# A change to a kernel

A Trainium2 kernel in raw Bass. Each change is traced through the code before it is run; then its result is given, and at the end why.

## The inputs

From the reference program:

~~~python
kernel_name = 'mk_adj_resnorm_d2_adj_r2_d7da6c'
~~~

The reference program's inputs, by name, type and shape:

~~~text
x: float32 [128, 64, 384]
adj: float32 [128, 64, 64]
L0_gnn_wq: float32 [384, 384]
L0_gnn_bq: float32 [384]
L0_gnn_wk: float32 [384, 384]
L0_gnn_bk: float32 [384]
L0_gnn_wv: float32 [384, 384]
L0_gnn_bv: float32 [384]
L0_gnn_wo: float32 [384, 384]
L0_gnn_bo: float32 [384]
L0_gnn_w1: float32 [384, 1536]
L0_gnn_b1: float32 [1536]
L0_gnn_w2: float32 [1536, 384]
L0_gnn_b2: float32 [384]
L0_gnn_alpha1: float32 [384]
L0_gnn_gamma1: float32 [384]
L0_gnn_alpha2: float32 [384]
L0_gnn_gamma2: float32 [384]
L1_gnn_Wq: float32 [384, 384]
L1_gnn_Wk: float32 [384, 384]
L1_gnn_Wv: float32 [384, 384]
L1_gnn_bv: float32 [384]
L1_gnn_Wo: float32 [384, 384]
L1_gnn_bo: float32 [384]
~~~

## The kernel

This version passes the check below. Parts that the changes do not touch are left out, as marked.

~~~python
from contextlib import ExitStack
import concourse.bass as bass
from concourse import mybir
F32 = mybir.dt.float32
F32R = mybir.dt.float32r
ALU = mybir.AluOpType
ACT = mybir.ActivationFunctionType
AX_X = mybir.AxisListType.X
P = 128
GRAPHS, NODES, D = 128, 64, 384
TOKENS = GRAPHS * NODES
TILES = 2
GROUP = TILES * P
GB = GROUP // NODES
NG = TOKENS // GROUP
KT = D // P
H0, H1 = 8, 12
DH0, DH1 = D // H0, D // H1
F = 1536
FC = F // P
FP = FC // 2
RING = 3
# ... lines 23 to 25 left out
N_TURNED = TILES * P // 32
# ... lines 27 to 35 left out
BLOCKS1, SPAN1 = head_blocks(H1)
NB0, NB1 = len(BLOCKS0), len(BLOCKS1)
# ... lines 38 to 44 stand in the diff
    with ExitStack() as ctx:
        def sb(name, shape, dt=F32):
            return ctx.enter_context(nc.sbuf_tensor(name, shape, dt))
        bank = [ctx.enter_context(nc.psum_tensor(f"a_bank{i}", [P, 512], F32)) for i in range(8)]
# ... lines 49 to 52 left out
        W = {n: [sb(f"a_{n}_{s}", [P, tall[n], wide[n]], F32R) for s in ("hi", "lo")] for n in ("w1", "w2")}
# ... lines 54 to 56 left out
        rows = {n: sb(f"a_{n}", [P, D]) for n in ("bo", "alpha1", "gamma1", "b2", "alpha2", "gamma2")}
        bv = sb("a_bv", [P, D])
        mask = sb("a_mask", [P, NB0])
# ... lines 60 to 66 stand in the diff
                 ("z", TILES * D), ("blocks", TILES * D)]
# ... lines 68 to 74 stand in the diff
        q = v["q"].rearrange("p (k n) -> p k n", k=KT)
# ... lines 76 to 79 left out
        prob = v["p"].rearrange("p (t c) -> p t c", t=TILES)
# ... lines 81 to 89 stand in the diff
        ssq1, ssq2, ssq3 = (sb(f"a_ssq{i}", [P, TILES]) for i in (1, 2, 3))
# ... lines 91 to 97 stand in the diff
            sem(n) for n in ("p_stored", "pt_loaded", "ctx_stored", "ctxt_loaded", "x1_stored", "x1t_loaded"))
        v_swapped = [sem(f"v_swapped{t}") for t in range(TILES)]
        pairs_zeroed, ones_set = sem("pairs_zeroed"), sem("ones_set")
        qk_mm, v_mm, s_mm, pv_mm, o_mm, f1_mm, f2_mm = (
            sem(n) for n in ("qk_mm", "v_mm", "s_mm", "pv_mm", "o_mm", "f1_mm", "f2_mm"))
        w_hi, xt_hi, q_done, x1t_hi, silu_done, hid_hi, exp_done, pt_done, ctxt_hi, sq1_done, sq2_done, sq3_done = (
            sem(n) for n in ("w_hi", "xt_hi", "q_done", "x1t_hi", "silu_done", "hid_hi", "exp_done",
                             "pt_done", "ctxt_hi", "sq1_done", "sq2_done", "sq3_done"))
        w_lo, kbias_set, xt_lo, k_done, x1t_lo, v_done, hid_lo, biased, maxed, shifted, rden_done, ctx_done = (
            sem(n) for n in ("w_lo", "kbias_set", "xt_lo", "k_done", "x1t_lo", "v_done", "hid_lo", "biased", "maxed",
                             "shifted", "rden_done", "ctx_done"))
        ctxt_lo, y1_done, x1_scaled, x1_done, y2_done, z_scaled, z_done, mean_done, x2_done, res_done = (
            sem(n) for n in ("ctxt_lo", "y1_done", "x1_scaled", "x1_done", "y2_done", "z_scaled", "z_done",
                             "mean_done", "x2_done", "res_done"))
# ... lines 112 to 116 left out
        ms1_done, ms2_done, ms3_done = (sem(f"ms{i}_done") for i in (1, 2, 3))
        SLOT = KT * D
# ... lines 119 to 122 left out
        next_pieces = [(n, next_w[m], attn_W[n], 0, KT, start["k_blocks"] + i * SLOT)
# ... lines 124 to 130 stand in the diff
        w1_hi, w1_lo, w2_hi, w2_lo = (sem(n) for n in ("w1_hi", "w1_lo", "w2_hi", "w2_lo"))
        next_loaded = [sem(f"next_loaded{i}") for i in range(4)]
        next_hi, next_lo = sem("next_hi"), sem("next_lo")
# ... lines 134 to 144 left out
        def halves(piece, s):
# ... lines 146 to 152 stand in the diff
            def load_xt(g):
                wait(sp, xt_lo, g)
                sp.dma_start(xt_raw.rearrange("p (k n) -> p k n", k=KT), xT[g]).then_inc(xt_loaded, 16)
            def load_adj(g):
                wait(sp, biased, TILES * g)
                sp.dma_start(adj_in[:], adj[g]).then_inc(adj_loaded, 16)
            def load_x(g):
                wait(sp, y1_done, TILES * g)
                sp.dma_start(x_bo, x[g]).then_inc(x_loaded, 16)
# ... lines 162 to 169 left out
            def store_p(g, t):
                sp.wait_ge(p_turned, TILES * g + t + 1)
                for s in range(P // 32):
                    sp.dma_start(scratch["p"][s, t], prob[32 * s:32 * s + 32, t, :].rearrange("p (u c) -> p u c", u=4)).then_inc(
                        p_stored, 16)
# ... lines 175 to 184 left out
            def load_ctxt(g):
                sp.wait_ge(ctx_stored, 16 * N_TURNED * (g + 1))
                sp.dma_start(turned_raw, scratch["ctxt"]).then_inc(ctxt_loaded, 16)
            def store_x1(g, t):
                sp.wait_ge(x1_turned, TILES * g + t + 1)
                store_blocks(blocks, scratch["x1"], t, x1_stored)
            def load_x1t(g):
                sp.wait_ge(x1_stored, 16 * N_TURNED * (g + 1))
                sp.dma_start(turned_raw, scratch["x1t"]).then_inc(x1t_loaded, 16)
            def store_x2(g):
                sp.wait_ge(res_done, TILES * (g + 1))
                sp.dma_start(x2[g], z).then_inc(x2_stored, 16)
            def store_x2t(g):
                for t in range(TILES):
                    sp.wait_ge(z_turned, TILES * g + t + 1)
                    store_blocks(z_blocks, x2T[g], t, x2t_stored)
# ... lines 201 to 213 stand in the diff
                rows_of = w["w1"].rearrange("(m k i) c -> m i k c", k=KT, i=32)
                for m in range(4):
                    sp.dma_start(w1_slots[i % len(w1_slots)][32 * m:32 * m + 32],
                                 rows_of[m][:, :, 512 * i:512 * i + 512]).then_inc(w1_loaded[i % len(w1_slots)], 16)
            def load_w2(which):
                for i in which:
                    if i >= len(w2_slots):
                        sp.wait_ge(w2_lo, i - len(w2_slots) + 1)
                    sp.dma_start(w2_slots[i % len(w2_slots)], w["w2"][i * P:(i + 1) * P, :]).then_inc(
                        w2_loaded[i % len(w2_slots)], 16)
# ... lines 224 to 230 left out
            for dst, name in ((bq, "bq"), (bk, "bk"), (mask, "mask0")):
                sp.dma_start(dst[:], w[name]).then_inc(early_loaded, 16)
            load_piece(sp, pieces[WV], w_loaded[WV], by_block=False)
            load_row(bv, "bv", early_loaded)
            load_row(rows["bo"], "bo", early_loaded)
            load_adj(0)
            load_xt(1)
# ... lines 238 to 248 stand in the diff
                    sp.wait_ge(ones_set, 1)
# ... lines 250 to 255 left out
                if nxt:
# ... lines 257 to 276 stand in the diff
                if late:
# ... lines 278 to 290 stand in the diff
            step(2, late=False)
# ... lines 292 to 302 left out
        def _(pe):
# ... lines 304 to 308 left out
            def qk(g):
                pe.wait_ge(xt_lo, g + 1)
# ... lines 311 to 317 stand in the diff
                    for s, (n, m) in enumerate(QK[u]):
                        for k in range(KT):
                            r = mm3(A[u][:, s * GROUP:(s + 1) * GROUP],
                                    [W[n][j][:, k, m * P:(m + 1) * P] for j in range(2)],
                                    [xt[j][:, k, :] for j in range(2)], k == 0, k == KT - 1)
                    r.then_inc(qk_mm, 1)
            def values(g, t):
                if isinstance(g, int) and g == 0:
# ... lines 326 to 331 stand in the diff
                    r = mm3(V_BANK[t][:, 0:D], [xt[j][:, k, t * P:(t + 1) * P] for j in range(2)],
                            [W["wv"][j][:, k, :] for j in range(2)], k == 0, k == KT - 1)
                r.then_inc(v_mm, 1)
            def pv(g, t, new):
                pe.wait_ge(pt_done, TILES * g + t + 1)
                pe.wait_ge(v_swapped[t], 32 * (g + 1))
                pe.wait_ge(v_kept, TILES * g + t + 1)
                if t == 0:
# ... lines 340 to 345 stand in the diff
                    for s in range(2):
# ... lines 347 to 367 left out
            def attn_out(g, t, new):
                if isinstance(g, int) and g == 0:
                    pe.wait_ge(w_lo, WO + 1)
# ... lines 371 to 376 stand in the diff
                    r = mm3(OUT_BANK[t][:, 0:D], [ctx_t[j][:, k, t * P:(t + 1) * P] for j in range(2)],
                            [W["wo"][j][:, k, :] for j in range(2)], k == 0, k == KT - 1)
                r.then_inc(o_mm, 1)
            def ffn1(f, p, new):
                if p == 0:
                    if isinstance(f, int) and f == 0:
# ... lines 383 to 389 stand in the diff
                    m = 2 * p + s
                    for k in range(KT):
                        r = mm3(A[p % 3][:, s * GROUP:(s + 1) * GROUP],
# ... lines 393 to 408 left out
            def step(g, new=True, nxt=True, back=True, ffn=True):
# ... lines 410 to 412 left out
                        pv(b, t, new)
# ... lines 414 to 439 stand in the diff
            for t in range(TILES):
                values(0, t)
# ... lines 442 to 451 left out
        def _(act):
# ... lines 453 to 455 left out
            def w1_high(i):
                act.wait_ge(w1_loaded[i % len(w1_slots)], 64 * (i // len(w1_slots) + 1))
                act.activation(W["w1"][0][:, :, 512 * i:512 * i + 512], w1_slots[i % len(w1_slots)], ACT.Copy).then_inc(w1_hi, 1)
            def w2_high(which):
                for i in which:
                    act.wait_ge(w2_loaded[i % len(w2_slots)], 16 * (i // len(w2_slots) + 1))
                    act.activation(W["w2"][0][:, i, :], w2_slots[i % len(w2_slots)], ACT.Copy).then_inc(w2_hi, 1)
            def split_x(g):
                act.wait_ge(xt_loaded, 16 * (g + 1))
                wait(act, v_mm, TILES * g)
                act.activation(xt[0][:].rearrange("p k n -> p (k n)"), xt_raw, ACT.Copy).then_inc(xt_hi, 1)
            def take_q(g, u):
# ... lines 468 to 485 left out
            def exp(g, t):
# ... lines 487 to 489 left out
                dst = pt[:, t, :].rearrange("p (r q h j) -> p r h q j", r=2, q=2, j=32)
# ... lines 491 to 493 left out
            def take_pt(g, t):
# ... lines 495 to 499 left out
                r.then_inc(pt_done, 1)
            def ctxt_high(g):
                act.wait_ge(ctxt_loaded, 16 * (g + 1))
                wait(act, o_mm, TILES * g)
                act.activation(ctx_t[0][:].rearrange("p k (n j) -> p k n j", j=32),
                               turned_raw.rearrange("p (n k j) -> p k n j", k=KT, j=32), ACT.Copy).then_inc(ctxt_hi, 1)
            def x1t_high(g):
                act.wait_ge(x1t_loaded, 16 * (g + 1))
                wait(act, f1_mm, FP * g)
                act.activation(x1_t[0][:].rearrange("p k (n j) -> p k n j", j=32),
                               turned_raw.rearrange("p (n k j) -> p k n j", k=KT, j=32), ACT.Copy).then_inc(x1t_hi, 1)
            def hidden(f, p):
                act.wait_ge(f1_mm, FP * f + p + 1)
                if isinstance(f, int) and f == 0 and p == 0:
                    act.wait_ge(w2_lo, FC)
# ... lines 515 to 537 left out
            act.wait_ge(early_loaded, 16 * N_EARLY)
            act.wait_ge(kbias_set, 1)
# ... lines 540 to 555 stand in the diff
                        exp(g, t)
                if first:
# ... lines 558 to 584 stand in the diff
                    high(next_pieces[2], next_loaded[2], 64, next_hi)
                    high(next_pieces[3], next_loaded[3], 16, next_hi)
# ... lines 587 to 605 stand in the diff
            step(3)
            with act.Fori(4, NG - 1) as g:
                step(g)
            step(NG - 1, nxt=False)
# ... lines 610 to 613 left out
        def _(dve):
            def low(piece, hi, count, done):
                dve.wait_ge(hi, count)
                dve.tensor_tensor(halves(piece, 1), stage(piece),
                                  halves(piece, 0).bitcast(F32), ALU.subtract).then_inc(done, 1)
            def w2_low(which):
                for i in which:
                    dve.wait_ge(w2_hi, i + 1)
                    dve.tensor_tensor(W["w2"][1][:, i, :], w2_slots[i % len(w2_slots)], W["w2"][0][:, i, :].bitcast(F32),
                                      ALU.subtract).then_inc(w2_lo, 1)
            def split_x(g):
                dve.wait_ge(xt_hi, g + 1)
                dve.tensor_tensor(xt[1][:].rearrange("p k n -> p (k n)"), xt_raw,
                                  xt[0][:].bitcast(F32).rearrange("p k n -> p (k n)"), ALU.subtract).then_inc(xt_lo, 1)
            def take_k(g):
                dve.wait_ge(qk_mm, 3 * g + 1)
                wait(dve, s_mm, TILES * g)
                for k in (1, 2):
                    for b in range(*SPAN0[k][:2]):
                        r = dve.tensor_scalar(k_blocks[:, :, b, :],
                                              A[0][:, (k - 1) * GROUP:k * GROUP].rearrange("p (g n) -> p g n", g=GB),
                                              bk[:, k:k + 1], mask[:, b:b + 1], ALU.add, ALU.mult)
                r.then_inc(k_done, 1)
            def turned_low(dst, hi, done, n):
                dve.wait_ge(hi, n)
                dve.tensor_tensor(dst[1][:].rearrange("p k (n j) -> p k n j", j=32),
                                  turned_raw.rearrange("p (n k j) -> p k n j", k=KT, j=32),
                                  dst[0][:].bitcast(F32).rearrange("p k (n j) -> p k n j", j=32),
                                  ALU.subtract).then_inc(done, 1)
            def take_v(g, t):
                dve.wait_ge(v_mm, TILES * g + t + 1)
                wait(dve, v_swapped[t], 32 * g)
                wait(dve, v_kept, TILES * (g - 1) + t + 1)
                dve.tensor_tensor(v_by_head[:, t, :, :, 0:DH0],
                                  V_BANK[t][:, 0:D].rearrange("p (h r d) -> p h r d", r=2, d=DH0),
                                  bv[:].rearrange("p (h r d) -> p h r d", r=2, d=DH0), ALU.add).then_inc(v_done, 1)
            def hidden_low(f, p):
                dve.wait_ge(hid_hi, FP * f + p + 1)
                dve.tensor_tensor(hid[1][:, p % RING, :], silu[:, p % 2, :], hid[0][:, p % RING, :].bitcast(F32),
                                  ALU.subtract).then_inc(hid_lo, 1)
            def soften(g, t):
# ... lines 655 to 666 left out
                dve.tensor_tensor(s, s, smax[:, t, :].unsqueeze(2).broadcast_to([P, H0, NODES]),
                                  ALU.subtract).then_inc(shifted, 1)
            def turn_p(g, t):
                dve.wait_ge(exp_done, TILES * g + t + 1)
                dve.transpose(prob[:, t, :], pt[:, t, :]).then_inc(p_turned, 1)
            def take_ctx(g, t):
                o = PV_BANK[t][:, 0:2 * VE].rearrange("p (h c) -> p h c", c=VW)
                dve.wait_ge(pv_mm, TILES * g + t + 1)
                dve.reciprocal(rden[:, t, :], o[:, :, DH0]).then_inc(rden_done, 1)
                dve.wait_ge(rden_done, TILES * g + t + 1)
                if t == 0:
                    wait(dve, x1t_lo, g)
                dve.tensor_tensor(ctxt[:, t, :].rearrange("p (h c) -> p h c", h=H0), o[:, :, 0:DH0],
                                  rden[:, t, :].unsqueeze(2).broadcast_to([P, H0, DH0]), ALU.mult).then_inc(ctx_done, 1)
            def turn_ctx(g, t):
                dve.wait_ge(ctx_done, TILES * g + t + 1)
                if t == 0:
                    wait(dve, x1_stored, 16 * N_TURNED * g)
                dve.transpose(blocks[:, t, :], ctxt[:, t, :]).then_inc(ctx_turned, 1)
            def take_y1(g, t):
                dve.wait_ge(o_mm, TILES * g + t + 1)
                if t == 0:
                    dve.wait_ge(xbo_done, g + 1)
                wait(dve, x1b2_done, TILES * (g - 1) + t + 1)
                dve.tensor_tensor(x1[:, t, :], OUT_BANK[t][:, 0:D], x_bo[:, t, :], ALU.add).then_inc(y1_done, 1)
# ... lines 692 to 698 left out
                    dve.tensor_tensor(x1[:, t, :], x1[:, t, :], rows["gamma1"][:], ALU.add).then_inc(x1_done, 1)
# ... lines 700 to 704 left out
            def take_y2(f, t):
                dve.wait_ge(f2_mm, FP * (f + 1))
                dve.wait_ge(x1b2_done, TILES * f + t + 1)
                if t == 0:
                    wait(dve, x2_stored, 16 * f)
                dve.tensor_tensor(z[:, t, :], ACC[t][:, 0:D], x1_b2[:, t, :], ALU.add).then_inc(y2_done, 1)
# ... lines 711 to 723 left out
            def layer_norm(e, stored):
# ... lines 725 to 736 left out
                    dve.tensor_tensor(z[:, t, :], z[:, t, :], shared["bo"][:], ALU.add).then_inc(res_done, 1)
# ... lines 738 to 749 left out
            take_k(0)
# ... lines 751 to 759 stand in the diff
                    for t in range(TILES):
                        turn_ctx(b, t)
# ... lines 762 to 793 stand in the diff
                    for t in range(TILES):
# ... lines 795 to 824 stand in the diff
            step(3)
            with dve.Fori(4, NG - 1) as g:
                step(g)
            step(NG - 1, nxt=False)
# ... lines 829 to 832 left out
        def _(pool):
# ... lines 834 to 859 left out
            def add_b2(g):
                for t in range(TILES):
                    pool.wait_ge(x1_done, TILES * g + t + 1)
                    wait(pool, y2_done, TILES * (g - 1) + t + 1)
                    pool.tensor_tensor(x1_b2[:, t, :], x1[:, t, :], rows["b2"][:], ALU.add).then_inc(x1b2_done, 1)
# ... lines 865 to 868 left out
            for i in range(N_W1):
                w1_low(i)
# ... lines 871 to 876 stand in the diff
                    bias_x(b)
                if late:
                    root3(e)
                if back:
                    if not ffn:
                        pool.wait_ge(const_loaded, 16 * N_CONST)
# ... lines 883 to 903 left out
def layer1(nc, block, sem, x2, x2T, adj, out, shared, last, free):
# ... lines 905 to 907 left out
    with ExitStack() as ctx:
        def sb(name, shape, dt=F32):
            return ctx.enter_context(nc.sbuf_tensor(name, shape, dt))
        one = [ctx.enter_context(nc.psum_tensor(f"b_bank{i}", [P, 512], F32)) for i in range(4)]
        two = [ctx.enter_context(nc.psum_tensor(f"b_banks{i}", [P, 1024], F32)) for i in range(2)]
        QK_BANK = (1, 0, 2)
        V_BANK, PV_BANK, TURN_BANK = (3, 1), (2, 0), (3, 2)
# ... lines 915 to 927 stand in the diff
        ctxt = sb("b_ctx", [P, TILES, D])
        unused = sb("b_unused", [P, TILES, D])
        ctx_t = [sb(f"b_ctxt_{s}", [P, TILES, D], F32R) for s in ("hi", "lo")]
        smax, samax, rden = (sb(f"b_{n}", [P, TILES, H1]) for n in ("smax", "samax", "rden"))
# ... lines 932 to 946 stand in the diff
            sem("b_" + n) for n in ("v_kept", "shifted", "var_done", "rstd_done", "shift_done"))
        @block.sync
        def _(sp):
            def load_xt(g):
                wait(sp, xt_lo, g)
                sp.dma_start(xt_raw, x2T[g]).then_inc(xt_loaded, 16)
# ... lines 953 to 962 left out
            def store(g):
                sp.wait_ge(out_done, TILES * (g + 1))
                sp.dma_start(out[g], normed[:]).then_inc(out_stored, 16)
# ... lines 966 to 972 stand in the diff
                    load_xt(g + 1)
# ... lines 974 to 998 left out
        def _(pe):
# ... lines 1000 to 1003 left out
            def qk(g, u):
# ... lines 1005 to 1019 left out
            def values(g, t):
# ... lines 1021 to 1116 left out
        def _(act):
            def xt_high(g):
                act.wait_ge(xt_loaded, 16 * (g + 1))
                wait(act, v_mm, TILES * g)
                act.activation(xt[0][:].rearrange("p k (n j) -> p k n j", j=32),
                               xt_raw.rearrange("p (n k j) -> p k n j", k=KT, j=32), ACT.Copy).then_inc(xt_hi, 1)
            def take_q(g, u):
# ... lines 1124 to 1147 left out
            def ctxt_high(g, t):
                act.wait_ge(ct_mm, TILES * g + t + 1)
                wait(act, o_mm, TILES * (g - 1) + t + 1)
                act.activation(ctx_t[0][:, t, :], one[TURN_BANK[t]][:, 0:D], ACT.Copy).then_inc(ctxt_hi, 1)
# ... lines 1152 to 1155 left out
            def norm(g):
                act.wait_ge(shift_done, g + 1)
                wait(act, out_stored, 16 * g)
# ... lines 1159 to 1165 stand in the diff
            last["scalar"][1]()
# ... lines 1167 to 1201 left out
        def _(dve):
            def xt_low(g):
                dve.wait_ge(xt_hi, g + 1)
                dve.tensor_tensor(xt[1][:].rearrange("p k (n j) -> p k n j", j=32),
                                  xt_raw.rearrange("p (n k j) -> p k n j", k=KT, j=32),
                                  xt[0][:].bitcast(F32).rearrange("p k (n j) -> p k n j", j=32),
                                  ALU.subtract).then_inc(xt_lo, 1)
            def take_k(g):
# ... lines 1210 to 1219 left out
            def take_v(g, t):
# ... lines 1221 to 1257 left out
            def finish(g):
                dve.wait_ge(res_loaded, 16 * (g + 1))
                wait(dve, out_done, TILES * g)
                for t in range(TILES):
                    dve.wait_ge(o_mm, TILES * g + t + 1)
                    dve.scalar_tensor_tensor(out=y[:, t, :], in0=two[t][:, 0:D], scalar=1.0, in1=res[:, t, :],
                                             op0=ALU.mult, op1=ALU.add, accum_out=ysum[:, t:t + 1]).then_inc(y_done, 1)
# ... lines 1265 to 1271 stand in the diff
                r = dve.memset(v_by_head[:, t, :, :, DH1:VW], 1.0)
            r.then_inc(ones_set, 1)
            take_k(0)
# ... lines 1275 to 1335 left out
def program(nc, a, out):
    x2 = nc.dram_tensor("x2", (TOKENS, D), F32).ap()
    x2T = nc.dram_tensor("x2T", (NG, P, TILES * D), F32).ap()
    p_turned = nc.dram_tensor("p_turned", (P, TILES * H0 * NODES), F32).ap()
# ... lines 1340 to 1345 left out
    xT = a["xT"].rearrange("(k p) (g n) -> g p k n", p=P, n=GROUP)
    scratch = {"pt": p_turned, "p": p_turned.rearrange("(u i) (t s c) -> s t i u c", i=32, t=TILES, s=P // 32),
# ... lines 1348 to 1353 left out
    with ExitStack() as ctx:
        def sb(name, shape, dt=F32):
            return ctx.enter_context(nc.sbuf_tensor(name, shape, dt))
        def sem(name):
            return ctx.enter_context(nc.semaphore(name))
        shared = {"W": {n: [sb(f"{n}_{s}", [P, KT, D], F32R) for s in ("hi", "lo")]
                        for n in ("wq", "wk", "wv", "wo")},
# ... lines 1361 to 1369 stand in the diff
    import concourse.bacc as bacc
    from concourse.bass_utils import run_bass_kernel_spmd
    def block_mask(heads, blocks):
        rows = np.arange(P)[:, None]
# ... lines 1374 to 1383 left out
        elif name in ("L0_gnn_bq", "L0_gnn_bk", "L0_gnn_b1"):
# ... lines 1385 to 1399 left out
~~~

## The check

Each version is built for the chip and then run in the instruction-level simulator with its race detector on. The run must end, and the outputs must be finite and agree with the reference within bounds. A version can fail by a data race, a semaphore race, a deadlock, NaN or inf, wrong values, a read of memory that it has not written, or a refusal by the build. The simulator fills memory that was never written with NaN and refuses most reads of bytes that still belong to an earlier tile.

## Change 1, to the kernel above

~~~diff
--- before.py
+++ after.py
@@ -38,7 +38,7 @@
 def wait(eng, sem, value):
     if not isinstance(value, int) or value > 0:
         eng.wait_ge(sem, value)
-def layer0(nc, block, sem, x, xT, adj, w, next_w, x2, x2T, scratch, shared):
+def layer0(nc, block, sem, x, xT, adj, w, next_w, x2, x2T, next_x, scratch, shared):
     VW = DH0 + 1
     VE = H0 // 2 * VW
     S = H0 * NODES
@@ -60,7 +60,7 @@
         kbias = sb("a_kbias", [P, NB0])
         bq, bk, b1 = sb("a_bq", [P, KT]), sb("a_bk", [P, KT]), sb("a_b1", [P, FC])
         half, eps_rms, eps_ln = (shared[n] for n in ("half", "eps_rms", "eps_ln"))
-        sizes = [("xt_raw", KT * GROUP), ("x_bo", TILES * D), ("x_res", TILES * D),
+        sizes = [("x_bo", TILES * D), ("x_res", TILES * D),
                  ("q", KT * GROUP), ("k_blocks", GB * NB0 * NODES), ("v_nat", TILES * 2 * VE),
                  ("v_pairs", GB * 2 * VE), ("p", TILES * S), ("pt", TILES * S),
                  ("ctx", TILES * D), ("x1", TILES * D), ("x1_b2", TILES * D), ("silu", 2 * 512),
@@ -68,7 +68,7 @@
         work = sb("a_work", [P, sum(n for _, n in sizes)])
         start = {name: sum(n for _, n in sizes[:i]) for i, (name, _) in enumerate(sizes)}
         v = {name: work[:, start[name]:start[name] + n] for name, n in sizes}
-        xt_raw, turned_raw = v["xt_raw"], v["ctx"]
+        xt_raw, turned_raw = shared["xt_raw"][:], v["ctx"]
         x_bo, x_res, ctxt, x1, x1_b2, z, blocks = (
             v[n].rearrange("p (t d) -> p t d", t=TILES) for n in ("x_bo", "x_res", "ctx", "x1", "x1_b2", "z", "blocks"))
         z_blocks = v["p"][:, 0:TILES * D].rearrange("p (t d) -> p t d", t=TILES)
@@ -81,9 +81,11 @@
         pt = v["pt"].rearrange("p (t c) -> p t c", t=TILES)
         silu = v["silu"].rearrange("p (s c) -> p s c", s=2)
         adj_in = sb("a_adj", [P, TILES, NODES])
-        xt = [sb(f"a_xt_{s}", [P, KT, GROUP], F32R) for s in ("hi", "lo")]
+        xt = shared["xt"]
         ctx_t = [sb(f"a_ctxt_{s}", [P, KT, GROUP], F32R) for s in ("hi", "lo")]
         x1_t = [sb(f"a_x1t_{s}", [P, KT, GROUP], F32R) for s in ("hi", "lo")]
+        with ExitStack() as before:
+            hid_stage = [before.enter_context(nc.sbuf_tensor(f"a_hid_stage{i}", [P, RING, 512], F32)) for i in range(2)]
         hid = [sb(f"a_hid_{s}", [P, RING, 512], F32R) for s in ("hi", "lo")]
         smax = sb("a_smax", [P, TILES, H0])
         rden = sb("a_rden", [P, TILES, H0])
@@ -91,7 +93,7 @@
         ms1, ms2, ms3 = (sb(f"a_ms{i}", [P, TILES]) for i in (1, 2, 3))
         rstd1, rstd2, rstd3 = (sb(f"a_rstd{i}", [P, TILES]) for i in (1, 2, 3))
         zsum, nmean, nmean_c = (sb(f"a_{n}", [P, TILES]) for n in ("zsum", "nmean", "nmean_c"))
-        early_loaded, const_loaded = sem("early_loaded"), sem("const_loaded")
+        early_loaded, const_loaded, late_loaded = sem("early_loaded"), sem("const_loaded"), sem("late_loaded")
         xt_loaded, x_loaded, res_loaded, adj_loaded, x2_stored, x2t_stored = (
             sem(n) for n in ("xt_loaded", "x_loaded", "res_loaded", "adj_loaded", "x2_stored", "x2t_stored"))
         p_stored, pt_loaded, ctx_stored, ctxt_loaded, x1_stored, x1t_loaded = (
@@ -124,7 +126,9 @@
                        for i, (n, m) in enumerate(zip(("wq", "wk", "wv", "wo"), ("Wq", "Wk", "Wv", "Wo")))]
         N_W1 = F // 512
         w1_slots = [work[:, start[n]:start[n] + KT * 512].rearrange("p (k c) -> p k c", k=KT) for n in ("x1", "x_bo")]
+        w1_slots.append(hid_stage[0][:])
         w2_slots = [work[:, start["silu"] + i * D:start["silu"] + (i + 1) * D] for i in range(2)]
+        w2_slots += [hid_stage[1][:].rearrange("p r c -> p (r c)")[:, i * D:(i + 1) * D] for i in range(4)]
         w_loaded = [sem(f"w_loaded{i}") for i in range(len(pieces))]
         w1_loaded = [sem(f"w1_loaded{i}") for i in range(len(w1_slots))]
         w2_loaded = [sem(f"w2_loaded{i}") for i in range(len(w2_slots))]
@@ -146,7 +150,7 @@
             _, _, dst, t, k, _ = piece
             return dst[s][:, t:t + k, :]
         N_EARLY = 3 + 2
-        N_CONST = len(rows) - 1 + 3 + 2
+        N_CONST, N_LATE = 4, 6
         last = {}
         @block.sync
         def _(sp):
@@ -201,13 +205,16 @@
             def load_row(dst, name, loaded):
                 sp.dma_start(dst[:], w[name].rearrange("(a d) -> a d", a=1).broadcast_to([P, D])).then_inc(loaded, 16)
             def load_consts():
-                for name in rows:
-                    if name != "bo":
-                        load_row(rows[name], name, const_loaded)
-                for dst, name in ((shared["mask"], "mask1"), (b1, "b1"), (shared["ident"], "ident")):
-                    sp.dma_start(dst[:], w[name]).then_inc(const_loaded, 16)
-                load_row(shared["bo"], "bo1", const_loaded)
-                load_row(shared["bv"], "bv1", const_loaded)
+                for name in ("alpha1", "gamma1", "b2"):
+                    load_row(rows[name], name, const_loaded)
+                sp.dma_start(b1[:], w["b1"]).then_inc(const_loaded, 16)
+            def load_late():
+                for name in ("alpha2", "gamma2"):
+                    load_row(rows[name], name, late_loaded)
+                for name in ("bo", "bv"):
+                    load_row(shared[name], name + "1", late_loaded)
+                for dst, name in ((shared["mask"], "mask1"), (shared["ident"], "ident")):
+                    sp.dma_start(dst[:], w[name]).then_inc(late_loaded, 16)
             def load_w1(i):
                 if i >= len(w1_slots):
                     sp.wait_ge(w1_lo, i - len(w1_slots) + 1)
@@ -238,11 +245,14 @@
             load_piece(sp, pieces[WO], w_loaded[WO], by_block=True)
             for i in range(2):
                 load_w1(i)
-            load_w2(range(0, 2))
+            def load_next_x():
+                sp.wait_ge(xt_lo, NG)
+                sp.wait_ge(x2t_stored, 16 * N_TURNED)
+                sp.dma_start(xt_raw, next_x).then_inc(shared["next_xt_loaded"], 16)
             def step(g, new=True, nxt=True, back=True, ffn=True, late=True):
                 b, f, e = g - 1, g - 2, g - 3
-                first = new and not back
-                if nxt and not first:
+                first, second = new and not back, back and not ffn
+                if nxt and ffn and late:
                     load_xt(g + 1)
                 if first:
                     sp.wait_ge(pairs_zeroed, 1)
@@ -257,20 +267,23 @@
                     load_adj(g + 1)
                 if back:
                     load_ctxt(b)
-                if new:
-                    for t in range(TILES):
-                        store_p(g, t)
-                if first:
-                    load_w1(2)
+                if second:
                     load_consts()
                 if new:
+                    for t in range(TILES):
+                        store_p(g, t)
                     load_pt(g)
                 if first:
-                    sp.wait_ge(w1_lo, N_W1)
-                if new and (nxt or back):
+                    load_xt(2)
+                    load_w1(2)
+                    sp.wait_ge(w1_lo, 2)
+                    load_x(0)
+                    load_w2(range(0, 6))
+                elif second:
+                    load_xt(3)
+                    load_x(1)
+                elif new:
                     load_x(g)
-                if first:
-                    load_w2(range(2, 10))
                 if back:
                     for t in range(TILES):
                         store_x1(b, t)
@@ -278,13 +291,15 @@
                     store_x2(e)
                 if back:
                     load_x1t(b)
-                if back and not ffn:
-                    load_w2(range(10, FC))
+                if second:
+                    load_w2(range(6, FC))
+                    load_late()
                 if late:
                     store_x2t(e)
                 if ffn:
                     load_res(f)
                 if ffn and not new and back:
+                    load_next_x()
                     load_next()
             step(0, back=False, ffn=False, late=False)
             step(1, ffn=False, late=False)
@@ -311,7 +326,7 @@
                 for u in range(3):
                     if isinstance(g, int) and g == 0:
                         pe.wait_ge(w_lo, WK + 1 if u == 0 else WQ + 1)
-                    elif isinstance(g, int) and g < 3:
+                    elif isinstance(g, int) and g < 4:
                         pe.wait_ge(*((k_done, g) if u == 0 else (q_done, 2 * (g - 1) + u)))
                     else:
                         pe.wait_ge(silu_done, FP * (g - 3) + 4 + u)
@@ -326,6 +341,8 @@
                     pe.wait_ge(w_lo, WV + 1)
                 elif isinstance(g, int) and g == 1:
                     pe.wait_ge(*((v_done, 1) if t == 0 else (biased, 1)))
+                elif isinstance(g, int) and g < 4:
+                    pe.wait_ge(*((ctx_done, TILES * (g - 1)) if t == 0 else (biased, TILES * (g - 1) + 1)))
                 else:
                     pe.wait_ge(y1_done, TILES * (g - 2) + t + 1)
                 for k in range(KT):
@@ -340,6 +357,8 @@
                     pe.wait_ge(biased, TILES * (g + 1))
                 elif new:
                     pe.wait_ge(v_done, TILES * (g + 1) + 1)
+                    if isinstance(g, int) and g < 3:
+                        wait(pe, y1_done, TILES * g)
                 else:
                     pe.wait_ge(y1_done, TILES * g)
                 for h in range(H0 // 2):
@@ -371,6 +390,8 @@
                 if t == 0:
                     pe.wait_ge(ctxt_lo, g + 1)
                     pe.wait_ge(ctx_done, TILES * (g + 1))
+                    if isinstance(g, int) and g < 2:
+                        pe.wait_ge(v_done, TILES * (g + 3))
                 elif new:
                     pe.wait_ge(biased, TILES * (g + 1) + 1)
                 for k in range(KT):
@@ -383,7 +404,8 @@
                         pe.wait_ge(w1_lo, N_W1)
                     pe.wait_ge(x1t_lo, f + 1)
                 if p < 3 and new:
-                    pe.wait_ge(*((k_done, f + 3) if p == 0 else (q_done, 2 * (f + 2) + p)))
+                    n = 1 if isinstance(f, int) and f == 0 else 0
+                    pe.wait_ge(*((k_done, f + 3 + n) if p == 0 else (q_done, 2 * (f + 2 + n) + p)))
                 else:
                     pe.wait_ge(silu_done, FP * f + p - 2)
                 for s in range(2):
@@ -414,26 +436,28 @@
                 if new:
                     for t in range(TILES):
                         scores(g, t, back)
-                if nxt and not ffn:
+                ahead = nxt and isinstance(g, int) and g < 3
+                if ahead:
                     qk(g + 1)
+                    for t in range(TILES):
+                        values(g + 1, t)
                 if ffn:
                     for p in range(3):
                         ffn1(f, p, new)
                     ffn2(f, 0)
                     ffn1(f, 3, new)
                     ffn2(f, 1)
-                    ffn1(f, 4, new)
                 if back:
                     for t in range(TILES):
                         attn_out(b, t, new)
                 if ffn:
+                    ffn1(f, 4, new)
                     ffn2(f, 2)
                     ffn1(f, 5, new)
                     for p in range(3, FP):
                         ffn2(f, p)
-                if nxt:
-                    if ffn:
-                        qk(g + 1)
+                if nxt and not ahead:
+                    qk(g + 1)
                     for t in range(TILES):
                         values(g + 1, t)
             qk(0)
@@ -540,16 +564,24 @@
             for u in (1, 2):
                 take_q(0, u)
             split_x(1)
+            def next_x():
+                act.wait_ge(shared["next_xt_loaded"], 16)
+                act.wait_ge(v_mm, TILES * NG)
+                act.activation(xt[0][:].rearrange("p k (n j) -> p k n j", j=32),
+                               xt_raw.rearrange("p (n k j) -> p k n j", k=KT, j=32), ACT.Copy).then_inc(shared["next_xt_hi"], 1)
             def step(g, new=True, nxt=True, back=True, ffn=True, late=True):
                 b, f, e = g - 1, g - 2, g - 3
                 first, second = new and not back, back and not ffn
+                ahead = nxt and isinstance(g, int) and g < 3
                 if first:
                     act.wait_ge(pairs_zeroed, 1)
                     act.wait_ge(ones_set, 1)
+                if ahead and not first:
+                    split_x(g + 1)
                 if new:
                     for t in range(TILES):
                         keep_v(g, t)
-                if ffn:
+                if ffn and not ahead:
                     hidden(f, 0)
                 if new:
                     for t in range(TILES):
@@ -558,27 +590,37 @@
                     high(pieces[WO], w_loaded[WO], 64, w_hi)
                     for i in range(2):
                         w1_high(i)
+                if second:
+                    w2_high(range(0, 6))
+                if ahead:
+                    for u in (1, 2):
+                        take_q(g + 1, u)
+                if ffn and ahead:
+                    x1t_high(f)
+                    hidden(f, 0)
                 if ffn:
                     hidden(f, 1)
-                if nxt and not first:
+                if nxt and not ahead:
                     split_x(g + 1)
+                if back:
+                    ctxt_high(b)
                 if ffn:
                     hidden(f, 2)
                     hidden(f, 3)
-                if back:
-                    ctxt_high(b)
                 if not new and ffn and not back:
                     for i in range(2):
                         high(next_pieces[i], next_loaded[i], 64, next_hi)
                 if late:
                     variance(e)
-                if ffn:
+                if second:
+                    act.wait_ge(const_loaded, 16 * N_CONST)
+                if ffn and not back:
                     hidden(f, 4)
                 if back:
-                    if second:
-                        act.wait_ge(const_loaded, 16 * N_CONST)
                     for t in range(TILES):
                         square(x1, y1_done, ssq1, sq1_done, TILES * b + t + 1, t, ctxt[:, t, :])
+                    if ffn:
+                        hidden(f, 4)
                 if ffn:
                     hidden(f, 5)
                 if not new and ffn and not back:
@@ -587,19 +629,19 @@
                 if new:
                     for t in range(TILES):
                         take_pt(g, t)
+                if first:
+                    w1_high(2)
+                if second:
+                    w2_high(range(6, FC))
                 if back and not second:
                     x1t_high(b)
-                if nxt:
+                if nxt and not ahead:
                     for u in (1, 2):
                         take_q(g + 1, u)
-                if first:
-                    w1_high(2)
-                    w2_high(range(0, 8))
-                if second:
-                    w2_high(range(8, FC))
-                    x1t_high(b)
                 if ffn and (new or back):
                     mean_square(f)
+                if ffn and back and not new:
+                    next_x()
             step(0, back=False, ffn=False, late=False)
             step(1, ffn=False, late=False)
             step(2, late=False)
@@ -751,9 +793,18 @@
             for t in range(TILES):
                 take_v(0, t)
             split_x(1)
+            def next_x():
+                dve.wait_ge(shared["next_xt_hi"], 1)
+                dve.tensor_tensor(xt[1][:].rearrange("p k (n j) -> p k n j", j=32),
+                                  xt_raw.rearrange("p (n k j) -> p k n j", k=KT, j=32),
+                                  xt[0][:].bitcast(F32).rearrange("p k (n j) -> p k n j", j=32),
+                                  ALU.subtract).then_inc(shared["next_xt_lo"], 1)
             def step(g, new=True, nxt=True, back=True, ffn=True, late=True):
                 b, f, e = g - 1, g - 2, g - 3
                 first, second = new and not back, back and not ffn
+                ahead = nxt and isinstance(g, int) and g < 3
+                if ahead and not first:
+                    split_x(g + 1)
                 if back:
                     for t in range(TILES):
                         take_ctx(b, t)
@@ -762,32 +813,43 @@
                 if new:
                     for t in range(TILES):
                         soften(g, t)
-                if ffn:
+                if ffn and not ahead:
                     hidden_low(f, 0)
                 if new:
                     for t in range(TILES):
                         turn_p(g, t)
+                if ahead:
+                    take_k(g + 1)
                 if first:
                     low(pieces[WO], w_hi, WO + 1, w_lo)
+                if ahead:
+                    for t in range(TILES):
+                        take_v(g + 1, t)
+                if second:
+                    w2_low(range(0, 6))
+                if ffn and ahead:
+                    turned_low(x1_t, x1t_hi, x1t_lo, f + 1)
+                    hidden_low(f, 0)
                 if ffn:
                     hidden_low(f, 1)
-                if nxt and not first:
+                if nxt and not ahead:
                     split_x(g + 1)
+                if back:
+                    turned_low(ctx_t, ctxt_hi, ctxt_lo, b + 1)
                 if late:
                     rms_norm(e)
                 if ffn:
                     hidden_low(f, 2)
                     hidden_low(f, 3)
-                if back:
-                    turned_low(ctx_t, ctxt_hi, ctxt_lo, b + 1)
                 if not new and ffn and not back:
                     for i in range(2):
                         low(next_pieces[i], next_hi, i + 1, next_lo)
+                if back:
+                    for t in range(TILES):
+                        take_y1(b, t)
                 if ffn:
                     hidden_low(f, 4)
                 if back:
-                    for t in range(TILES):
-                        take_y1(b, t)
                     if second:
                         dve.wait_ge(const_loaded, 16 * N_CONST)
                     scale_x1(b)
@@ -795,30 +857,27 @@
                         turn_x1(b, t)
                 if ffn:
                     hidden_low(f, 5)
+                if not new and ffn and not back:
+                    for i in range(2, 4):
+                        low(next_pieces[i], next_hi, i + 1, next_lo)
+                if isinstance(g, int) and g == 3:
+                    dve.wait_ge(late_loaded, 16 * N_LATE)
                 if late:
                     layer_norm(e, g + 1 if new else NG)
-                if nxt:
+                if nxt and not ahead:
                     take_k(g + 1)
                 if ffn:
                     for t in range(TILES):
                         take_y2(f, t)
                 if back and not second:
                     turned_low(x1_t, x1t_hi, x1t_lo, b + 1)
-                if first:
+                if second:
+                    w2_low(range(6, FC))
+                if nxt and not ahead:
                     for t in range(TILES):
                         take_v(g + 1, t)
-                    w2_low(range(0, 8))
-                if second:
-                    for t in range(TILES):
-                        take_v(g + 1, t)
-                    w2_low(range(8, FC))
-                    turned_low(x1_t, x1t_hi, x1t_lo, b + 1)
-                elif nxt and not first:
-                    for t in range(TILES):
-                        take_v(g + 1, t)
-                if not new and ffn and not back:
-                    for i in range(2, 4):
-                        low(next_pieces[i], next_hi, i + 1, next_lo)
+                if ffn and back and not new:
+                    next_x()
             step(0, back=False, ffn=False, late=False)
             step(1, ffn=False, late=False)
             step(2, late=False)
@@ -871,6 +930,8 @@
             pool.wait_ge(early_loaded, 16 * N_EARLY)
             def step(g, new=True, nxt=True, back=True, ffn=True, late=True):
                 b, f, e = g - 1, g - 2, g - 3
+                if isinstance(g, int) and g == 3:
+                    pool.wait_ge(late_loaded, 16 * N_LATE)
                 if late:
                     bias_res(e)
                 if back:
@@ -915,13 +976,12 @@
         W = {n: shared["W"][n.lower()] for n in ("Wq", "Wk", "Wv", "Wo")}
         ident, mask = shared["ident"], shared["mask"]
         half, eps_ln, bv = shared["half"], shared["eps_ln"], shared["bv"]
-        xt_raw, res, y, normed = (sb(f"b_{n}", [P, TILES, D]) for n in ("xt_raw", "res", "y", "normed"))
-        xt_raw = xt_raw[:].rearrange("p t d -> p (t d)")
+        res, y, normed = (sb(f"b_{n}", [P, TILES, D]) for n in ("res", "y", "normed"))
+        xt_raw, xt = shared["xt_raw"][:], shared["xt"]
         adj_in = sb("b_adj", [P, TILES, NODES])
         v_pairs = sb("b_v_pairs", [P, GB, 2 * VE])
         v_nat = sb("b_v_nat", [P, TILES, 2 * VE])
         v_by_head = v_nat[:].rearrange("p t (r h c) -> p t h r c", r=2, c=VW)
-        xt = [sb(f"b_xt_{s}", [P, KT, GROUP], F32R) for s in ("hi", "lo")]
         q = sb("b_q", [P, KT, GROUP])
         k_blocks = sb("b_k_blocks", [P, GB, NB1, NODES])
         score, prob, pt = (sb(f"b_{n}", [P, TILES, S]) for n in ("score", "p", "pt"))
@@ -932,15 +992,14 @@
         ysum, nmean, nmean_c, ssq = (sb(f"b_{n}", [P, TILES]) for n in ("ysum", "nmean", "nmean_c", "ssq"))
         var, rstd, ymean = (sb(f"b_{n}", [P, TILES]) for n in ("var", "rstd", "ymean"))
         pairs_zeroed, ones_set = sem("b_pairs_zeroed"), sem("b_ones_set")
-        xt_loaded, res_loaded, adj_loaded, out_stored = (sem("b_" + n) for n in (
-            "xt_loaded", "res_loaded", "adj_loaded", "out_stored"))
+        xt_loaded, xt_hi, xt_lo = (shared[n] for n in ("next_xt_loaded", "next_xt_hi", "next_xt_lo"))
+        res_loaded, adj_loaded, out_stored = (sem("b_" + n) for n in ("res_loaded", "adj_loaded", "out_stored"))
         v_swapped = [sem(f"b_v_swapped{t}") for t in range(TILES)]
         qk_mm, v_mm, s_mm, pt_mm, pv_mm, ct_mm, o_mm = (sem("b_" + n) for n in (
             "qk_mm", "v_mm", "s_mm", "pt_mm", "pv_mm", "ct_mm", "o_mm"))
-        xt_hi, q_done, exp_done, pt_done, ctxt_hi = (sem("b_" + n) for n in (
-            "xt_hi", "q_done", "exp_done", "pt_done", "ctxt_hi"))
-        xt_lo, k_done, v_done, biased, maxed, magnitude, rden_done, rden_masked, ctx_done, ctxt_lo = (
-            sem("b_" + n) for n in ("xt_lo", "k_done", "v_done", "biased", "maxed", "magnitude", "rden_done",
+        q_done, exp_done, pt_done, ctxt_hi = (sem("b_" + n) for n in ("q_done", "exp_done", "pt_done", "ctxt_hi"))
+        k_done, v_done, biased, maxed, magnitude, rden_done, rden_masked, ctx_done, ctxt_lo = (
+            sem("b_" + n) for n in ("k_done", "v_done", "biased", "maxed", "magnitude", "rden_done",
                                     "rden_masked", "ctx_done", "ctxt_lo"))
         y_done, mean_done, out_done, sq_done = (sem("b_" + n) for n in ("y_done", "mean_done", "out_done", "sq_done"))
         v_kept, shifted, var_done, rstd_done, shift_done = (
@@ -966,7 +1025,6 @@
             sp.wait_ge(*free["f1_mm"])
             sp.wait_ge(free["x2_stored"], 16 * (NG - 1))
             sp.wait_ge(free["x2t_stored"], 16 * N_TURNED * (NG - 1))
-            load_xt(0)
             load_adj(0)
             def step(g, front=True, back=True, late=True, more=True):
                 if front and more:
@@ -1159,7 +1217,6 @@
                 for t in range(TILES):
                     act.activation(normed[:, t, :], y[:, t, :], ACT.Identity, bias=ymean[:, t:t + 1],
                                    scale=rstd[:, t:t + 1]).then_inc(out_done, 1)
-            xt_high(0)
             last["scalar"][0]()
             for u in range(2):
                 take_q(0, u)
@@ -1265,7 +1322,6 @@
                 dve.wait_ge(y_done, TILES * (g + 1))
                 dve.tensor_scalar(nmean[:], ysum[:], -1.0 / D, None, ALU.mult).then_inc(mean_done, 1)
                 dve.tensor_scalar(nmean_c[:], ysum[:], -ROOT / D, None, ALU.mult).then_inc(mean_done, 1)
-            xt_low(0)
             last["vector"][0]()
             dve.memset(v_pairs[:], 0.0).then_inc(pairs_zeroed, 1)
             for t in range(TILES):
@@ -1361,9 +1417,11 @@
                   "ident": sb("ident", [P, P]), "mask": sb("mask_l1", [P, NB1]), "bo": sb("bo_l1", [P, D]),
                   "bv": sb("bv_l1", [P, D])}
         shared |= {n: sb(n, [P, TILES]) for n in ("half", "eps_rms", "eps_ln")}
+        shared |= {"xt": [sb(f"xt_{s}", [P, KT, GROUP], F32R) for s in ("hi", "lo")], "xt_raw": sb("xt_raw", [P, KT * GROUP])}
+        shared |= {n: sem(n) for n in ("next_xt_loaded", "next_xt_hi", "next_xt_lo")}
         block = ctx.enter_context(nc.Block())
         last, free = layer0(nc, block, sem, groups(a["x"]), xT, groups(a["adj"]), w0, w1, groups(x2),
-                            x2T.rearrange("g (m i) (s c) -> g s i m c", i=32, c=D // 4), scratch, shared)
+                            x2T.rearrange("g (m i) (s c) -> g s i m c", i=32, c=D // 4), x2T[0], scratch, shared)
         layer1(nc, block, sem, groups(x2), x2T, groups(a["adj"]), groups(out), shared, last, free)
 def kernel(**inputs):
     import numpy as np
~~~

### Trace

1. Hunks in the diff's order.
- `layer0` gains `next_x`.
- `xt_raw` leaves `work`; `xt_raw` and `xt` become `shared` buffers.
- `hid_stage` (two [P, 3, 512] tensors) is allocated and released just before `hid`.
- `late_loaded` is added.
- `w1_slots` goes to 3 and `w2_slots` to 6, the new ones in `hid_stage`.
- Constants split into `N_CONST = 4` and `N_LATE = 6`, through `load_consts` and `load_late`.
- SP reorders `load_xt`, `load_x`, `load_w1`, `load_w2` and adds `load_next_x`.
- PE changes waits in `qk`, `values`, `pv`, `attn_out`, `ffn1`, and runs `qk` and `values` early in steps 0 to 2 (`ahead`).
- ACT and DVE reorder their steps, moving `x1t_high` and `turned_low(x1_t, ...)` for group 0.
- Pool waits on `late_loaded` at step 3.
- Layer 1 takes `xt`, `xt_raw` and three semaphores from `shared` and drops its own first load and split.

2. Staging in `hid_stage`. Each tensor is 3 × 512 = 1536 elements per partition, and a w1 slot is KT × 512 = 1536. Four w2 slots are 4 × 384 = 1536. Sizes match. Does `hid` get written while staging is still read? `hidden(0, 0)` carries `act.wait_ge(w2_lo, FC)`, so all twelve w2 slots have been read. The w1 slot is closed by `pe.wait_ge(w1_lo, N_W1)` in `ffn1`, which precedes the `f1_mm` that `hidden` waits on.

3. Slot counts. `load_w1(2)` has i = 2 < 3, so it makes no reuse wait, and slot 2 is new. `load_x(0)` overwrites slot 1 (`x_bo`, `x_res`) after `sp.wait_ge(w1_lo, 2)`, which covers slots 0 and 1. `load_w2(range(6, FC))` waits for `w2_lo` from 1 to 6 in turn, and DVE's `w2_low(range(0, 6))` in step 1 supplies those.

4. Step 0. SP reaches `load_xt(2)` needing `xt_lo` ≥ 2; `split_x(0)` and `split_x(1)` supply it in the preamble. PE runs `qk(1)` and `values(1, t)`. DVE runs `take_k(1)` on `qk_mm` ≥ 4, then `take_v(1, t)` on `v_mm` 3 and 4. ACT reaches `w1_high(0)` and `w1_high(1)` before `take_pt`, so the SP wait `w1_lo` ≥ 2 can be met. `w1_high(2)` follows `take_pt(0)`, whose `load_pt` is earlier on SP. The printed part of step 0 shows no cycle.

5. Step 1 (`second` true, `ahead` true). On DVE the order is `split_x(2)`, `take_ctx(0, t)`, `turn_ctx(0, t)`, `soften(1, t)`, `turn_p(1, t)`, `take_k(2)`, `take_v(2, t)`, `w2_low(0..5)`, `turned_low(ctx_t, ...)`, `take_y1(0, t)`, the constants wait, `scale_x1(0)`, `turn_x1(0, t)`, `w2_low(6..11)`. `split_x(2)` needs `xt_hi` ≥ 3, which needs `v_mm` ≥ 4 from `values(1, t)` on PE in step 0, and that is met. `take_ctx(0, 0)` calls `wait(dve, x1t_lo, 0)`, and `wait` emits nothing for integer 0.

6. Which of these increments `x1t_lo`? Its increment is in `turned_low(x1_t, x1t_hi, x1t_lo, n)`. The old step 1 had it under `if second:`; those lines are removed. What stays is `if back and not second:` followed by `turned_low(x1_t, x1t_hi, x1t_lo, b + 1)`, and in step 1 `second` is true, so it is skipped. At the end of DVE's step 1, `x1t_lo` is 0.

7. Step 2 (g = 2, b = 1, f = 0, `ffn` and `ahead` true). DVE begins with `if ahead and not first: split_x(g + 1)`, that is `split_x(3)`. Its supply exists: `load_xt(3)` on SP in step 1 and `values(2, t)` on PE in step 1. Next comes `if back: for t in range(TILES): take_ctx(b, t)`, so `take_ctx(1, 0)`. Its printed body has `if t == 0: wait(dve, x1t_lo, g)` with g = 1. The helper emits `eng.wait_ge(sem, value)` when the value is above 0, so DVE waits for `x1t_lo` ≥ 1.

8. Who can raise it? The new call is `if ffn and ahead: turned_low(x1_t, x1t_hi, x1t_lo, f + 1)`, which stands after `take_ctx`, `soften`, `turn_p`, `take_k` and `take_v` in the same DVE step. The Trainium skill says the VectorE queue is strict FIFO, so a later instruction cannot pass the blocked wait. The other `turned_low(x1_t, ...)` is later still. DVE waits for its own later instruction.

9. Could some printed line raise `x1t_lo` earlier on another engine? `x1t_high` increments `x1t_hi` only, and SP's `load_x1t` increments `x1t_loaded`. The body of `take_ctx` lies outside every hunk, so its wait is unchanged. The wait also has a purpose: `ctxt` and `turned_raw` are both `v["ctx"]`, where x1 transposed for group 0 still sits until `turned_low` reads it. ACT's new order (`x1t_high(0)` after `take_q(3, u)`) also depends on DVE's and PE's progress, but even with that done DVE does not move.

10. Remaining places, briefly. `ffn1(1, 0)` in step 3 waits for `k_done` ≥ 4, met early, while A[0] last held `ffn1(0, 3)`. The body of `ffn2` is left out, so its wait on the hidden halves, which would order this, is unseen. `attn_out(0, 0)` waits for `v_done` ≥ 6, which `take_v(2, t)` supplies. `pv(1)` adds `y1_done` ≥ 2, supplied in step 1. `values(3, 0)` waits for `ctx_done` ≥ 4, which the blocked `take_ctx(1, t)` would supply, so PE stops as well. Bank assignments are left out.

11. Weighing. The DVE self-wait at the start of step 2 is met on every schedule and needs no unseen line. The `ffn1` bank question belongs to step 3, after the stall. SBUF growth is small, since layer 1 gives up its own `xt` and `xt_raw`, and the staging shares bytes with `hid`. The forecast is that the run stops with DVE waiting for `x1t_lo` ≥ 1 in `take_ctx(1, 0)` and the other engines backing up behind it.

Verdict before the run: it deadlocks (chance of passing: 3 in 100).

### Result

The version deadlocked.

~~~text
DeadlockException: Deadlock detected!
simulate(): machine quiescent with 36 timeline(s) still parked — deadlock:
  core 0 I-191: parked on SemWait { wait: SyncWait { sync_type: semaphore, id: 164, ant_name: Some("ctx_turned"), wait_mode: sem_ge_imm, wait_value: Some(3), wait_reg: None }, receive_overhead_ns: 0 }
  core 0 I-2766: parked on SemWait { wait: SyncWait { sync_type: semaphore, id: 150, ant_name: Some("shifted"), wait_mode: sem_ge_imm, wait_value: Some(5), wait_reg: None }, receive_overhead_ns: 4 }
  core 0 I-3474: parked on SemWait { wait: SyncWait { sync_type: semaphore, id: 145, ant_name: Some("x1t_lo"), wait_mode: sem_ge_imm, wait_value: Some(1), wait_reg: None }, receive_overhead_ns: 7 }
  core 0 I-4138: parked on SemWait { wait: SyncWait { sync_type: semaphore, id: 138, ant_name: Some("sq1_done"), wait_mode: sem_ge_imm, wait_value: Some(4), wait_reg: None }, receive_overhead_ns: 35 }
[cut]
~~~

## Trying a fix

Trace steps 6 to 8 hold: I-3474's `x1t_lo` ≥ 1 is `take_ctx(1, 0)`; the message is cut. Group 0's `x1t_high` and `turned_low` must return to step 1. Likewise DVE's `late_loaded` wait stands after `rms_norm(0)`, which likely reads `alpha2`; it moves before.

~~~diff
--- before.py
+++ after.py
@@ -597,5 +597,4 @@
                         take_q(g + 1, u)
                 if ffn and ahead:
-                    x1t_high(f)
                     hidden(f, 0)
                 if ffn:
@@ -634,5 +633,5 @@
                 if second:
                     w2_high(range(6, FC))
-                if back and not second:
+                if back:
                     x1t_high(b)
                 if nxt and not ahead:
@@ -829,5 +828,4 @@
                     w2_low(range(0, 6))
                 if ffn and ahead:
-                    turned_low(x1_t, x1t_hi, x1t_lo, f + 1)
                     hidden_low(f, 0)
                 if ffn:
@@ -837,4 +835,6 @@
                 if back:
                     turned_low(ctx_t, ctxt_hi, ctxt_lo, b + 1)
+                if isinstance(g, int) and g == 3:
+                    dve.wait_ge(late_loaded, 16 * N_LATE)
                 if late:
                     rms_norm(e)
@@ -861,6 +861,4 @@
                     for i in range(2, 4):
                         low(next_pieces[i], next_hi, i + 1, next_lo)
-                if isinstance(g, int) and g == 3:
-                    dve.wait_ge(late_loaded, 16 * N_LATE)
                 if late:
                     layer_norm(e, g + 1 if new else NG)
@@ -870,5 +868,5 @@
                     for t in range(TILES):
                         take_y2(f, t)
-                if back and not second:
+                if back:
                     turned_low(x1_t, x1t_hi, x1t_lo, b + 1)
                 if second:
~~~

In step 1, `turn_x1(0, t)` feeds `store_x1`, `load_x1t`, `x1t_high(0)` and then `turned_low`, so `x1t_lo` is 1 before `take_ctx(1, 0)`. ACT first runs `w2_high(range(6, FC))`, whose loads need only `w2_lo` ≤ 6, already supplied, so no cycle forms. `load_late` is issued in step 1, so its earlier wait is met. The main risk is a race or stall in steps 2 and 3 hidden so far, over banks whose names are left out; passing is more likely than not. Chance of passing: 72 in 100.

The patched version passed the check.

The run confirms that group 0's split, back in step 1, ends the stall; the patched version was not run on a chip. The patch cures the cycle. Step 1 is not the only possible place, though the try says "must": as long as `take_ctx(1, 0)` keeps its wait and x1 transposed its place in `v["ctx"]`, on DVE `turned_low` has to stand ahead of `take_ctx(1, 0)`, and on ACT `x1t_high(0)` ahead of anything that waits for what DVE does after it (not run). The patch gives up the change's delay of `x1t_high(0)` and its `turned_low` into step 2, so ACT and DVE finish them before step 2 begins. The moved `late_loaded` wait rests on a guess at the left-out body of `rms_norm`, and no run tested it alone.

## Why change 1 failed

An engine that runs its waits in program order cannot be released by an increment that stands behind the wait; this follows from the Trainium skill on TensorE, which says that ScalarE and VectorE queues are strict FIFO. A chip would hang too. The message names no engine, and PE's `ffn1(0, 0)` waits for the same count, but PE cannot have reached it: `values(3, 0)` stands ahead and waits for `ctx_done` ≥ 4, which only `take_ctx(1, t)` can supply.

Before the change, the `if second:` branch raised the count before step 2. The wait guards real bytes, because `ctxt` and `turned_raw` are both `v["ctx"]`: dropping it alone would let `take_ctx(1, 0)` overwrite group 0's transposed x1 (not run).

The trace in hindsight. The forecast was right. Steps 6 to 8 decided it, and they hold. Recounted, the supporting numbers hold too: `xt_hi` 3 and `v_mm` 4 for `split_x(2)`, `v_done` 6, `ctx_done` 4, and `w2_lo` 1 to 6. Step 2 miscounts in "all twelve w2 slots": `w2_slots` has six slots, and it is twelve blocks of w2 that have been read; its conclusion stands. Step 10's doubt about A[0] in `ffn1(1, 0)` rested on the left-out body of `ffn2`. The deadlock does not settle it; the patched version leaves those waits alone and passed the check, which says nothing certain of a chip. Step 4 limited itself to the printed part of step 0.

To carry over. When a call that increments a semaphore moves to a later pipeline step, list every wait on that semaphore and check that none whose count needs this increment stands ahead of it on the same in-order engine, nor ahead, on any engine, of an instruction that the increment itself depends on. Before weakening such a wait, find the shared buffer that it guards.
